# A change to a kernel

A Trainium2 kernel in raw Bass. Each change is traced through the code before it is run; then its result is given, and at the end why.

## The inputs

From the reference program:

~~~python
kernel_name = 'mk_vit_tower_d1_tok_img1024_r4_2e0b2f'
~~~

The reference program's inputs, by name, type and shape:

~~~text
x: float32 [16, 3, 96, 96]
L0_tok_W: float32 [256, 768]
L0_tok_b: float32 [256]
L0_tok_cls_token: float32 [1, 1, 256]
L0_tok_pos_embedding: float32 [1, 37, 256]
L0_attn_wq: float32 [256, 256]
L0_attn_wk: float32 [64, 256]
L0_attn_wv: float32 [64, 256]
L0_attn_wo: float32 [256, 256]
L0_ffn_w_router: float32 [256, 8]
L0_ffn_wi: float32 [8, 256, 1024]
L0_ffn_wo: float32 [8, 1024, 256]
~~~

## The kernel

This version passes the check below. Parts that the changes do not touch are left out, as marked.

~~~python
from contextlib import ExitStack
import numpy as np
import concourse.bass as bass
from concourse import mybir
F32 = mybir.dt.float32
BF16 = mybir.dt.bfloat16
I32 = mybir.dt.int32
U32 = mybir.dt.uint32
ALU = mybir.AluOpType
ACT = mybir.ActivationFunctionType
AX = mybir.AxisListType
P = 128
B, C, IMG, PATCH, D = 16, 3, 96, 16, 256
GRID = IMG // PATCH
S = GRID * GRID + 1
SP = S + 2
N = B * S
NC = -(-N // P)
LAST = N - (NC - 1) * P
KP = C * PATCH * PATCH // P
KD = D // P
NKV, GS, HD = 4, 4, 16
GT = NKV * S
MS = 2 * S
GV = NKV * (HD + 1)
IG = 2
NG = B // IG
BH = B // 2
HALF = N // 2
E, F, TOPK = 8, 1024, 2
FC = F // P
CAP = 192
CR = CAP // 2
WIDTHS = (128, 152, CAP)
BLOCKS = -(-N // CAP)
EROWS = BLOCKS * CAP
EPS = 1e-5
NEG = -1e30
def most_tiles_over():
    best = np.zeros(N * TOPK + 1, int)
    for _ in range(E):
        nxt = best.copy()
        for extra in range(1, BLOCKS):
            need = CAP * extra + 1
            nxt[need:] = np.maximum(nxt[need:], best[:-need] + extra)
        best = nxt
    return int(best[-1])
OVER = most_tiles_over()
OVER += OVER % 2
T_END = E + OVER
ROWS = E * EROWS + (OVER + 1) * CAP
DW = D + 16
EXTRA = {
# ... lines 54 to 65 left out
CHUNK_BANK = [7, 7, 0, 1, 7]
C_IDENT = 0
C_AMASK = C_IDENT + P
C_GMASK = C_AMASK + GT
C_VMASK = C_GMASK + NKV
C_UPPER = C_VMASK + 2 * NKV
C_EXPERT = C_UPPER + P
C_BASE = C_EXPERT + E
C_LIMIT = C_BASE + E
C_TILE = C_LIMIT + BLOCKS - 1
C_END = C_TILE + OVER
# ... lines 77 to 91 left out
def position_rows():
    n = np.arange(N)
    rows = np.zeros((3, SP, N + 2), np.float32)
    for s in range(S):
        rows[:, s, :N] = n % S == s
    rows[:, S, :N] = n % S != 0
    rows[:, S + 1, :N] = n % S == 0
    rows[1:, :, N] = -1
    rows[2:, :, N + 1] = -1
    return rows.reshape(3 * SP, N + 2)
def rows_of(c):
    return P if c < NC - 1 else LAST
def images_of(c):
    return -(-(c * P + rows_of(c)) // (IG * S))
def vit_block(nc, patches, w_tok, embeddings, wq, wk, wv, wo, w_router, wi, w2, consts, pos_rows, out):
    ctx = ExitStack()
    with ctx:
        def sb(name, shape, dt=F32):
            return ctx.enter_context(nc.sbuf_tensor(name, shape, dt))
        def sem(name):
            return ctx.enter_context(nc.semaphore(name))
        rows = nc.dram_tensor("rows", [ROWS, DW], F32, kind="Internal").ap()
        patches_sb = sb("patches_sb", [P, KP, N])
        w_tok_sb = sb("w_tok_sb", [P, KP, D])
        pos_rows_sb = sb("pos_rows_sb", [3 * SP, N + 2])
        pos_rows_bf = sb("pos_rows_bf", [3 * SP, N], BF16)
        pos_sb = sb("pos_sb", [3 * SP, D])
        pos_bf = sb("pos_bf", [3 * SP, D], BF16)
        pos_part = sb("pos_part", [3 * SP, D], BF16)
        cst = sb("cst", [P, C_END])
        wq_sb = sb("wq_sb", [P, KD, 2, P])
        wk_sb = sb("wk_sb", [P, KD, 2, NKV * HD])
        wv_sb = sb("wv_sb", [P, KD, NKV * HD])
        wo_sb = sb("wo_sb", [P, 2, D])
        wr_sb = sb("wr_sb", [P, KD, E])
        wr_mean = sb("wr_mean", [P, E])
        wr_c = sb("wr_c", [P, KD, E])
        amask = sb("amask", [P, GT], BF16)
        ident_bf = sb("ident_bf", [P, P], BF16)
        upper_bf = sb("upper_bf", [P, P], BF16)
        ones_bf = sb("ones_bf", [P, P], BF16)
        mean_of = sb("mean_of", [P, P])
        half = sb("half", [P, 1])
        spare = sb("spare", [CR, 2, DW])
        h = sb("h", [P, NC, D])
        xn = sb("xn", [P, NC, D])
        xr = sb("xr", [P, NC, TOPK, DW])
        xnT = sb("xnT", [P, KD, N])
        stats = sb("stats", [P, NC, 6])
        mv = sb("mv", [P, NC, 2])
        var = sb("var", [P, NC, 2])
        root = sb("root", [P, NC])
        newton = sb("newton", [P, NC])
        shift_n = sb("shift_n", [P, NC])
        rstd = sb("rstd", [P, NC])
        twice = sb("twice", [P, KD, B, 2, S])
        qT = sb("qT", [P, B, 2, S])
        kbd = sb("kbd", [P, B, NKV, S])
        vbd = sb("vbd", [MS, B, 2, NKV, HD + 1])
        top = sb("top", [MS, 2, 2, IG * NKV])
        prob = sb("prob", [MS, 2, 2, IG * NKV, S])
        probT = sb("probT", [MS, IG, 4 * MS])
        rsum = sb("rsum", [MS, 4 * NKV])
        ctxn = sb("ctxn", [MS, IG, 2 * NKV * HD])
        ctxT = sb("ctxT", [P, 2, N])
        best = sb("best", [P, NC, 8])
        best_at = sb("best_at", [P, NC, 8], U32)
        neg_top = sb("neg_top", [P, NC])
        ex = sb("ex", [P, NC, 8])
        den = sb("den", [P, NC])
        mask = sb("mask", [P, NC, TOPK, E])
        both = sb("both", [P, NC, E], BF16)
        base_bf = sb("base_bf", [1, E], BF16)
        place_k = sb("place_k", [P, NC, TOPK, E])
        slot_f = sb("slot_f", [P, NC, TOPK])
        slot = sb("slot", [P, NC, TOPK], I32)
        beyond = sb("beyond", [1, E, BLOCKS - 1])
        used = sb("used", [1, E])
        end = sb("end", [1, E])
        ended = sb("ended", [1, OVER, E])
        begun = sb("begun", [1, OVER, E])
        o_expert = sb("o_expert", [1, OVER])
        o_block = sb("o_block", [1, OVER])
        o_row = sb("o_row", [1, OVER])
        over_tab = sb("over_tab", [1, 2, OVER], I32)
        over_any = sb("over_any", [1, 1], I32)
        past = sb("past", [1, len(WIDTHS) - 1, E])
        width_of = sb("width_of", [1, E], I32)
        wi_sb = sb("wi_sb", [P, 2, KD, F])
        w2_sb = sb("w2_sb", [P, 2, FC, D])
        x_sb = sb("x_sb", [CR, 2, 2, DW])
        to = sb("to", [CR, 2], I32)
        row_gate = sb("row_gate", [CR, 2])
        x_T = sb("x_T", [P, KD, CAP])
        hidT = sb("hidT", [P, FC, CAP])
        yT = sb("yT", [P, KD, CAP])
        y_sb = sb("y_sb", [CR, 2, D])
        ident = cst[:, C_IDENT:C_IDENT + P]
        ps = ctx.enter_context(nc.psum_tensor("ps", [P, 8, 512], F32))
        UP, DOWN, XT, YO = 0, 4, 6, 7
        pos_in = sem("pos_in")
        patch_in = [sem(f"patch_in{k}") for k in range(KP)]
        pos_ready = sem("pos_ready")
        const_in = sem("const_in")
        attn_in = sem("attn_in")
        wi_in = [sem(f"wi_in{i}") for i in range(2)]
        w2_in = [sem(f"w2_in{i}") for i in range(2)]
        cleared = sem("cleared")
        rows_ready = sem("rows_ready")
        const_ready = sem("const_ready")
        tok_done = sem("tok_done")
        h_ready = sem("h_ready")
        stats_ready = sem("stats_ready")
        root_ready = sem("root_ready")
        xn_ready = sem("xn_ready")
        xnT_done = sem("xnT_done")
        xnT_ready = sem("xnT_ready")
        twice_ready = sem("twice_ready")
        q_done = sem("q_done")
        q_ready = sem("q_ready")
        k_done = sem("k_done")
        k_ready = sem("k_ready")
        v_done = sem("v_done")
        v_ready = sem("v_ready")
        s_done = sem("s_done")
        top_ready = sem("top_ready")
        shifted = sem("shifted")
        p_ready = sem("p_ready")
        pT_done = sem("pT_done")
        pT_ready = sem("pT_ready")
        c_done = sem("c_done")
        rsum_ready = sem("rsum_ready")
        ctxn_ready = sem("ctxn_ready")
        cT_done = sem("cT_done")
        ctxT_ready = sem("ctxT_ready")
        wo_done = sem("wo_done")
        stats2_ready = sem("stats2_ready")
        root2_ready = sem("root2_ready")
        xn2_ready = sem("xn2_ready")
        h2_ready = sem("h2_ready")
        h2T_done = sem("h2T_done")
        h2T_ready = sem("h2T_ready")
        colsum_done = sem("colsum_done")
        logits_done = sem("logits_done")
        norm_ready = sem("norm_ready")
        neg_ready = sem("neg_ready")
        ex_ready = sem("ex_ready")
        both_ready = sem("both_ready")
        rank_done = sem("rank_done")
        place_ready = sem("place_ready")
        slots_ready = sem("slots_ready")
        over_ready = sem("over_ready")
        width_ready = sem("width_ready")
        scattered = sem("scattered")
        x_in = [sem(f"x_in{i}") for i in range(2)]
        gates_ready = sem("gates_ready")
        to_ready = sem("to_ready")
        xT_done = sem("xT_done")
        xT_ready = sem("xT_ready")
        up_done = sem("up_done")
        hid_ready = sem("hid_ready")
        down_done = sem("down_done")
        yT_ready = sem("yT_ready")
        yo_done = sem("yo_done")
        y_ready = sem("y_ready")
        y_out = sem("y_out")
        gate_ready = sem("gate_ready")
        out_begun = sem("out_begun")
        step = sem("step")
        pool_step = sem("pool_step")
        block = ctx.enter_context(nc.Block())
        def over(eng):
            eng.wait_ge(over_ready, 1)
            return eng.value_load(over_any[0:1, 0:1], min_val=0, max_val=OVER) > 0
        @block.sync
        def _(sp):
            for k in range(KP):
                sp.dma_start(w_tok_sb[:, k, :], w_tok[:, k, :]).then_inc(patch_in[k], 16)
                sp.dma_start(patches_sb[:, k, :], patches[:, k, :]).then_inc(patch_in[k], 16)
            sp.dma_start(cst[:, :], consts).then_inc(const_in, 16)
            for i in range(2):
                sp.dma_start(wk_sb[:, :, i, :], wk).then_inc(attn_in, 16)
            sp.dma_start(wq_sb[:, :, :, :], wq).then_inc(attn_in, 16)
            sp.dma_start(wv_sb[:, :, :], wv).then_inc(attn_in, 16)
            sp.dma_start(wo_sb[:, :, :], wo).then_inc(attn_in, 16)
            sp.dma_start(wr_sb[:, :, :], w_router.rearrange("(k p) e -> p k e", p=P)).then_inc(attn_in, 16)
            sp.wait_ge(cleared, 1)
            sp.dma_start(rows.rearrange("(n p r) d -> p n (r d)", p=CR, r=2),
                         spare[:, :, :].rearrange("p r d -> p (r d)").unsqueeze(1)
                         .to_broadcast([CR, ROWS // CAP, 2 * DW])).then_inc(rows_ready, 16)
            def load_wi(e, i):
                sp.dma_start(wi_sb[:, i, :, :],
                             wi[bass.ds(e, 1), :, :].rearrange("a (k p) f -> p (a k) f", p=P)
                             ).then_inc(wi_in[i], 16)
            def load_w2(e, i):
                sp.dma_start(w2_sb[:, i, :, :].rearrange("p k d -> p (k d)"),
                             w2[bass.ds(e, 1), :, :].rearrange("a (p k) d -> p (a k d)", p=P)
                             ).then_inc(w2_in[i], 16)
            def load_x(row, i):
                sp.dma_start(x_sb[:, i, :, :], rows[bass.ds(row, CAP), :].rearrange("(p r) d -> p r d", r=2)
                             ).then_inc(x_in[i], 16)
            def load_tile(t, i, row, e):
                sp.wait_ge(up_done, FC // 2 * (t - 1))
                load_wi(e, i)
                sp.wait_ge(down_done, t - 1)
                load_w2(e, i)
                sp.wait_ge(xT_done, t - 1)
                sp.wait_ge(to_ready, t - 1)
                load_x(row, i)
            for i in range(2):
                load_wi(i, i)
                load_w2(i, i)
            sp.dma_start(out[N:N + CAP, :].rearrange("(p r) d -> p r d", r=2), spare[:, :, 0:D]).then_inc(out_begun, 16)
            for c in range(NC):
                n = rows_of(c)
                sp.wait_ge(h2_ready, c + 1)
                sp.dma_start(out[c * P:c * P + n, :], h[0:n, c, :]).then_inc(out_begun, 16)
            sp.wait_ge(scattered, 16 * TOPK * NC)
            for i in range(2):
                load_x(i * EROWS, i)
            with sp.Fori(1, E // 2) as k:
                for i in range(2):
                    t = 2 * k + i
                    load_tile(t, i, t * EROWS, t)
            with sp.If(over(sp)):
                with sp.Fori(E // 2, T_END // 2) as k:
                    for i in range(2):
                        t = 2 * k + i
                        e = sp.value_load(over_tab[0:1, 0, bass.ds(t - E, 1)], min_val=0, max_val=E - 1)
                        row = sp.value_load(over_tab[0:1, 1, bass.ds(t - E, 1)], min_val=0, max_val=ROWS - CAP)
                        load_tile(t, i, row, e)
                sp.wait_ge(y_out, 32 * T_END)
            sp.wait_ge(y_out, 32 * E)
        @block.gpsimd
        def _(pool):
            steps = [0]
            def chain(ins):
                steps[0] += 1
                ins.then_inc(pool_step, 1)
                pool.wait_ge(pool_step, steps[0])
            chain(pool.memset(spare[:, :, :], 0.0))
            pool.iota(spare[:, :, D:D + 1].bitcast(I32), [[1, 2], [0, 1]], base=N,
                      channel_multiplier=2).then_inc(cleared, 1)
            chain(pool.memset(xr[:, :, :, D:DW], 0.0))
            pool.iota(xr[:, :, :, D:D + 1].bitcast(I32), [[P, NC], [0, TOPK], [0, 1]], base=0,
                      channel_multiplier=1).then_inc(rows_ready, 1)
            chain(pool.memset(half[:, :], -0.5))
            def root_of(c, wanted, ready):
                n = rows_of(c)
                pool.wait_ge(wanted, c + 1)
                pool.tensor_tensor(root[0:n, c:c + 1], var[0:n, c, 0:1], half[0:n, :], ALU.pow).then_inc(ready, 1)
            def scatter(c):
                n = rows_of(c)
                pool.wait_ge(xn2_ready, c + 1)
                pool.wait_ge(gate_ready, c + 1)
                pool.wait_ge(slots_ready, c + 1)
                for j in range(TOPK):
                    pool.indirect_dma_start(
                        out=rows, out_offset=bass.IndirectOffsetOnAxis(ap=slot[0:n, c, j:j + 1], axis=0),
                        in_=xr[0:n, c, j, :], in_offset=None).then_inc(scattered, 16)
            for c in range(NC):
                root_of(c, stats_ready, root_ready)
            root_of(0, stats2_ready, root2_ready)
            pool.wait_ge(rows_ready, 16 + 1)
            scatter(0)
            root_of(1, stats2_ready, root2_ready)
            scatter(1)
            root_of(2, stats2_ready, root2_ready)
            root_of(3, stats2_ready, root2_ready)
            root_of(4, stats2_ready, root2_ready)
            scatter(2)
            scatter(3)
            scatter(4)
            def results(t):
                pool.wait_ge(y_ready, t + 1)
                if not (isinstance(t, int) and t == 0):
                    pool.wait_ge(y_out, 32 * t)
                pool.nop(nofuse=True)
                for r in range(2):
                    pool.indirect_dma_start(
                        out=out, out_offset=bass.IndirectOffsetOnAxis(ap=to[:, r:r + 1], axis=0),
                        in_=y_sb[:, r, :], in_offset=None, compute_op=ALU.add).then_inc(y_out, 16)
            pool.wait_ge(out_begun, 16 * (NC + 1))
            results(0)
            with pool.Fori(1, E) as t:
                results(t)
            with pool.If(over(pool)):
                with pool.Fori(E, T_END) as t:
                    results(t)
        @block.scalar
        def _(act):
            def first_rows(c):
                n = rows_of(c)
                act.wait_ge(tok_done, c + 1)
                act.activation(h[0:n, c, :], ps[0:n, c, 0:D], ACT.Copy).then_inc(h_ready, 1)
            def first_T(c):
                n = rows_of(c)
                act.wait_ge(xnT_done, c + 1)
                act.activation(xnT[:, :, c * P:c * P + n],
                               ps[:, 5 + c % 2, 0:KD * n].rearrange("p (k n) -> p k n", k=KD),
                               ACT.Copy).then_inc(xnT_ready, 1)
            def keys(j):
                act.wait_ge(k_done, j + 1)
                for g in range(NKV):
                    act.activation(kbd[:, BH * j:BH * j + BH, g, :],
                                   ps[:, 3 * j, 0:HALF].rearrange("p (b t) -> p b t", t=S), ACT.Copy,
                                   scale=cst[:, C_GMASK + g:C_GMASK + g + 1]).then_inc(k_ready, 1)
            def queries(j):
                for m in range(2):
                    act.wait_ge(q_done, 2 * j + m + 1)
                    act.activation(qT[:, BH * j:BH * j + BH, m, :],
                                   ps[:, (1, 4)[j] + m, 0:HALF].rearrange("p (b s) -> p b s", s=S),
                                   ACT.Copy).then_inc(q_ready, 1)
            def exps(i):
                act.wait_ge(shifted, i + 1)
                act.activation(prob[:, i % 2, :, :, :], prob[:, i % 2, :, :, :], ACT.Exp,
                               scale=HD ** -0.5).then_inc(p_ready, 1)
            def probs_out(i):
                for b in range(IG):
                    act.wait_ge(pT_done, 2 * i + b + 1)
                    act.activation(probT[:, b, :], ps[0:MS, 4 + b, 0:4 * MS], ACT.Copy).then_inc(pT_ready, 1)
            def context_out(i):
                act.wait_ge(cT_done, i + 1)
                act.activation(
                    ctxT[:, :, i * IG * S:(i + 1) * IG * S].rearrange("p m (b s) -> p b m s", s=S),
                    ps[:, 6, IG * 2 * GV:IG * 2 * GV + IG * MS].rearrange("p (b m s) -> p b m s", b=IG, m=2),
                    ACT.Copy).then_inc(ctxT_ready, 1)
            def extra(i, at):
                for stage, c in EXTRA.get((i, at), ()):
                    n = rows_of(c)
                    bank = CHUNK_BANK[c]
                    if stage == "X":
                        act.wait_ge(h2T_done, c + 1)
                        act.activation(xnT[:, :, c * P:c * P + n],
                                       ps[:, bank, D:D + KD * n].rearrange("p (k n) -> p k n", k=KD),
                                       ACT.Copy).then_inc(h2T_ready, 1)
                    if stage == "R":
                        act.wait_ge(neg_ready, c + 1)
                        act.activation(ex[0:n, c, :], best[0:n, c, :], ACT.Exp, bias=neg_top[0:n, c:c + 1],
                                       scale=rstd[0:n, c:c + 1], accum_out=den[0:n, c:c + 1]).then_inc(ex_ready, 1)
                        act.wait_ge(norm_ready, c + 1)
                        act.activation(xr[0:n, c, :, 0:D], h[0:n, c, :].unsqueeze(1).to_broadcast([n, TOPK, D]),
                                       ACT.Identity, bias=shift_n[0:n, c:c + 1],
                                       scale=rstd[0:n, c:c + 1]).then_inc(xn2_ready, 1)
            act.dma_start(pos_sb[:, :], embeddings).then_inc(pos_in, 16)
            act.dma_start(pos_rows_sb[:, :], pos_rows).then_inc(pos_in, 16)
            first_rows(0)
            first_rows(1)
            first_rows(2)
            first_rows(3)
            first_T(0)
            first_T(1)
            first_T(2)
            first_rows(4)
            act.wait_ge(const_in, 16)
            keys(0)
            queries(0)
            first_T(3)
            first_T(4)
            exps(0)
            keys(1)
            queries(1)
            probs_out(0)
            exps(1)
            for i in range(NG):
                extra(i, "a")
                if i + 1 < NG:
                    probs_out(i + 1)
                context_out(i)
                if i + 2 < NG:
                    exps(i + 2)
                extra(i, "b")
            def hidden(t):
                for q in range(FC // 2):
                    act.wait_ge(up_done, FC // 2 * t + q + 1)
                    act.activation(hidT[:, 2 * q:2 * q + 2, :],
                                   ps[:, UP + q, 0:2 * CAP].rearrange("p (k n) -> p k n", k=2),
                                   ACT.Gelu_apprx_tanh).then_inc(hid_ready, 1)
            with act.Fori(0, E) as t:
                hidden(t)
            with act.If(over(act)):
                with act.Fori(E, T_END) as t:
                    hidden(t)
        @block.vector
        def _(dve):
            steps = [0]
            def chain(ins):
                dve.wait_ge(step, counted(ins))
            def counted(ins):
                steps[0] += 1
                ins.then_inc(step, 1)
                return steps[0]
# ... lines 484 to 494 left out
            def moments(c, ready):
                n = rows_of(c)
                chain(dve.bn_stats(stats[0:n, c, :], h[0:n, c, :]))
                chain(dve.bn_aggr(mv[0:n, c, :], stats[0:n, c, :]))
                dve.tensor_scalar(var[0:n, c, 0:1], mv[0:n, c, 1:2], EPS, None, ALU.add).then_inc(ready, 1)
                dve.tensor_scalar(var[0:n, c, 1:2], mv[0:n, c, 1:2], EPS, -0.5, ALU.add, ALU.mult).then_inc(step, 1)
                steps[0] += 1
            def normalise(c, wanted, dst, src, ready):
                n = rows_of(c)
                r, w = root[0:n, c:c + 1], newton[0:n, c:c + 1]
                dve.wait_ge(wanted, c + 1)
                dve.wait_ge(step, steps[0])
                chain(dve.tensor_scalar(w, r, var[0:n, c, 1:2], r, ALU.mult, ALU.mult))
                chain(dve.tensor_scalar(rstd[0:n, c:c + 1], w, 1.5, r, ALU.add, ALU.mult))
                dve.tensor_scalar(dst, src, mv[0:n, c, 0:1], rstd[0:n, c:c + 1],
                                  ALU.subtract, ALU.mult).then_inc(ready, 1)
            def doubled(j):
                for i in range(2):
                    dve.tensor_copy(
                        twice[:, :, BH * j:BH * j + BH, i, :],
                        xnT[:, :, j * HALF:(j + 1) * HALF].rearrange("p k (b s) -> p k b s", s=S)
                    ).then_inc(twice_ready, 1)
            vmask = cst[0:MS, C_VMASK:C_VMASK + 2 * NKV].rearrange("p (q g) -> p q g", q=2)
            def values(j):
                dve.wait_ge(v_done, j + 1)
                for pair in range(2):
                    dve.tensor_tensor(
                        vbd[:, BH * j:BH * j + BH, pair, :, 0:HD],
                        ps[0:MS, 7 - j, :].rearrange("p (b g d) -> p b g d", g=NKV, d=HD),
                        vmask[:, pair, :].unsqueeze(1).unsqueeze(3).to_broadcast([MS, BH, NKV, HD]),
                        ALU.mult).then_inc(v_ready, 1)
            def first_norm(c):
                n = rows_of(c)
                normalise(c, root_ready, xn[0:n, c, :], h[0:n, c, :], xn_ready)
# ... lines 529 to 547 left out
            def shift(i):
                par = i % 2
                sc = ps[0:MS, 2 * par:2 * par + 2, 0:IG * GT].rearrange("p m (g t) -> p m g t", t=S)
                dve.wait_ge(s_done, 2 * (i + 1))
                dve.tensor_reduce(top[:, par, :, :], sc, AX.X, ALU.max).then_inc(top_ready, 1)
                dve.wait_ge(top_ready, i + 1)
                if i >= 2:
                    dve.wait_ge(pT_done, 2 * (i - 1))
                dve.tensor_tensor(prob[:, par, :, :, :], sc,
                                  top[:, par, :, :].unsqueeze(3).to_broadcast([MS, 2, IG * NKV, S]),
                                  ALU.subtract).then_inc(shifted, 1)
            def context(i):
                dve.wait_ge(c_done, i + 1)
                acc = ps[0:MS, 6, 0:IG * 2 * GV].rearrange("p (r d) -> p r d", d=HD + 1)
                dve.reciprocal(rsum[:, :], acc[:, :, HD]).then_inc(rsum_ready, 1)
                dve.wait_ge(rsum_ready, i + 1)
                dve.tensor_tensor(ctxn[:, :, :].rearrange("p b (r d) -> p (b r) d", d=HD), acc[:, :, 0:HD],
                                  rsum[:, :].unsqueeze(2).to_broadcast([MS, 4 * NKV, HD]),
                                  ALU.mult).then_inc(ctxn_ready, 1)
# ... lines 567 to 573 left out
                                          ALU.add).then_inc(h2_ready, 1)
                    if stage == "M":
                        dve.wait_ge(h2_ready, c + 1)
                        moments(c, stats2_ready)
                    if stage == "R":
                        col = slice(c, c + 1)
                        dve.wait_ge(logits_done, c + 1)
                        logits = ps[0:n, bank, 0:E]
                        found = counted(dve.max(best[0:n, c, :], logits))
                        dve.wait_ge(root2_ready, c + 1)
                        bent = counted(dve.tensor_scalar(newton[0:n, col], root[0:n, col], var[0:n, c, 1:2],
                                                         root[0:n, col], ALU.mult, ALU.mult))
                        dve.wait_ge(step, found)
                        placed = counted(dve.max_index(best_at[0:n, c, :], best[0:n, c, :], logits))
                        dve.wait_ge(step, bent)
                        scaled = counted(dve.tensor_scalar(rstd[0:n, col], newton[0:n, col], 1.5, root[0:n, col],
                                                           ALU.add, ALU.mult))
                        dve.wait_ge(step, placed)
                        masked = counted(dve.tensor_tensor(
                            mask[0:n, c, :, :],
                            cst[0:n, C_EXPERT:C_EXPERT + E].unsqueeze(1).to_broadcast([n, TOPK, E]),
                            best_at[0:n, c, 0:TOPK].unsqueeze(2).to_broadcast([n, TOPK, E]), ALU.is_equal))
                        dve.wait_ge(step, scaled)
                        dve.tensor_scalar(neg_top[0:n, col], best[0:n, c, 0:1], rstd[0:n, col], -1.0,
                                          ALU.mult, ALU.mult).then_inc(neg_ready, 1)
                        dve.wait_ge(step, masked)
                        dve.tensor_tensor(both[0:n, c, :], mask[0:n, c, 0, :], mask[0:n, c, 1, :],
                                          ALU.add).then_inc(both_ready, 1)
                        dve.tensor_scalar(shift_n[0:n, col], mv[0:n, c, 0:1], rstd[0:n, col], -1.0,
                                          ALU.mult, ALU.mult).then_inc(norm_ready, 1)
                    if stage == "K":
                        dve.wait_ge(rank_done, c + 1)
                        dve.tensor_tensor(
                            place_k[0:n, c, :, :], mask[0:n, c, :, :],
                            ps[0:n, bank, 16:16 + E].unsqueeze(1).to_broadcast([n, TOPK, E]),
                            ALU.mult).then_inc(place_ready, 1)
                        dve.wait_ge(ex_ready, c + 1)
                        turned = counted(dve.reciprocal(den[0:n, c:c + 1], den[0:n, c:c + 1]))
                        dve.wait_ge(place_ready, c + 1)
                        summed = counted(dve.tensor_reduce(slot_f[0:n, c, :], place_k[0:n, c, :, :], AX.X, ALU.add))
                        dve.wait_ge(step, turned)
                        dve.tensor_scalar(xr[0:n, c, :, D + 1], ex[0:n, c, 0:TOPK], den[0:n, c:c + 1], None,
                                          ALU.mult).then_inc(gate_ready, 1)
                        dve.wait_ge(step, summed)
                        dve.tensor_copy(slot[0:n, c, :], slot_f[0:n, c, :]).then_inc(slots_ready, 1)
            values(0)
            dve.wait_ge(xnT_ready, NC)
            doubled(1)
            shift(0)
            values(1)
            shift(1)
            dve.wait_ge(colsum_done, 1)
            chain(dve.tensor_copy(wr_mean[:, :], ps[:, 7, 0:E]))
            dve.tensor_tensor(wr_c[:, :, :], wr_sb[:, :, :], wr_mean[:, :].unsqueeze(1).to_broadcast([P, KD, E]),
                              ALU.subtract).then_inc(const_ready, 1)
            for i in range(NG):
                context(i)
                extra(i, "a")
                if i + 2 < NG:
                    shift(i + 2)
                extra(i, "b")
            count = ps[0:1, CHUNK_BANK[NC - 1], 32:32 + E]
            for w in range(len(WIDTHS) - 1):
                enough = counted(dve.tensor_scalar(past[:, w, :], count, float(WIDTHS[w]), None, ALU.is_gt))
            dve.wait_ge(step, enough)
            dve.tensor_tensor(width_of[:, :], past[:, 0, :], past[:, 1, :], ALU.add).then_inc(width_ready, 1)
            chain(dve.tensor_tensor(
                beyond[:, :, :], count.unsqueeze(2).to_broadcast([1, E, BLOCKS - 1]),
                cst[0:1, C_LIMIT:C_LIMIT + BLOCKS - 1].unsqueeze(1).to_broadcast([1, E, BLOCKS - 1]), ALU.is_gt))
            chain(dve.tensor_reduce(used[:, :], beyond[:, :, :], AX.X, ALU.add))
            chain(dve.tensor_tensor_scan(end[:, :], used[:, :], used[:, :], 0.0, ALU.add, ALU.max))
            j_of = cst[0:1, C_TILE:C_TILE + OVER]
            ends = end[:, :].unsqueeze(1).to_broadcast([1, OVER, E])
            chain(dve.tensor_tensor(ended[:, :, :], ends, j_of.unsqueeze(2).to_broadcast([1, OVER, E]), ALU.is_le))
            chain(dve.tensor_reduce(o_expert[:, :], ended[:, :, :], AX.X, ALU.add))
            chain(dve.tensor_tensor(begun[:, :, :], ended[:, :, :], ends, ALU.mult))
            chain(dve.tensor_reduce(o_block[:, :], begun[:, :, :], AX.X, ALU.max))
            chain(dve.tensor_tensor(o_block[:, :], j_of, o_block[:, :], ALU.subtract))
            chain(dve.tensor_scalar(o_block[:, :], o_block[:, :], 1.0, float(CAP), ALU.add, ALU.mult))
            chain(dve.scalar_tensor_tensor(o_row[:, :], o_expert[:, :], float(EROWS), o_block[:, :],
                                           ALU.mult, ALU.add))
            dve.tensor_scalar(over_tab[:, 0, :], o_expert[:, :], float(E - 1), None, ALU.min)
            chain(dve.tensor_copy(over_tab[:, 1, :], o_row[:, :]))
            dve.tensor_copy(over_any[:, :], end[:, E - 1:E]).then_inc(over_ready, 1)
            def rows_T(t):
                dve.wait_ge(xT_done, t + 1)
                dve.tensor_copy(x_T[:, :, :],
                                ps[:, XT, 0:KD * CAP].rearrange("p (k n) -> p k n", k=KD)).then_inc(xT_ready, 1)
            def targets(t, i):
                if not (isinstance(t, int) and t == 0):
                    dve.wait_ge(y_out, 32 * t)
                dve.tensor_copy(row_gate[:, :], x_sb[:, i, :, D + 1]).then_inc(gates_ready, 1)
                dve.tensor_copy(to[:, :], x_sb[:, i, :, D].bitcast(I32)).then_inc(to_ready, 1)
            def result(t):
                dve.wait_ge(down_done, t + 1)
                dve.tensor_copy(yT[:, :, :], ps[:, DOWN:DOWN + KD, 0:CAP]).then_inc(yT_ready, 1)
                dve.wait_ge(yo_done, t + 1)
                if not (isinstance(t, int) and t == 0):
                    dve.wait_ge(y_out, 32 * t)
                dve.wait_ge(gates_ready, t + 1)
                dve.tensor_tensor(y_sb[:, :, :], ps[0:CR, YO, :].rearrange("p (r d) -> p r d", r=2),
                                  row_gate[:, :].unsqueeze(2).to_broadcast([CR, 2, D]),
                                  ALU.mult).then_inc(y_ready, 1)
            def tile(t, i):
                rows_T(t + 1)
                targets(t, i)
                result(t)
            rows_T(0)
            tile(0, 0)
            with dve.Fori(1, E // 2) as k:
                tile(2 * k - 1, 1)
                tile(2 * k, 0)
            targets(E - 1, 1)
            result(E - 1)
            with dve.If(over(dve)):
                rows_T(E)
                tile(E, 0)
                with dve.Fori(E // 2 + 1, T_END // 2) as k:
                    tile(2 * k - 1, 1)
                    tile(2 * k, 0)
                targets(T_END - 1, 1)
                result(T_END - 1)
        @block.tensor
        def _(pe):
            def embed(c, k):
                n = rows_of(c)
                pe.matmul(ps[0:n, c, 0:D], patches_sb[:, k, c * P:c * P + n], w_tok_sb[:, k, :],
                          start=(k == 0), stop=False)
                if k == KP - 1:
                    pe.matmul(ps[0:n, c, 0:D], pos_rows_bf[:, c * P:c * P + n], pos_bf[:, :],
                              start=False, stop=True).then_inc(tok_done, 1)
            def first_T(c):
                n = rows_of(c)
                pe.wait_ge(xn_ready, c + 1)
                if c >= 2:
                    pe.wait_ge(xnT_ready, c - 1)
                for k in range(KD):
                    mm = pe.transpose(ps[:, 5 + c % 2, k * n:(k + 1) * n], xn[0:n, c, k * P:(k + 1) * P],
                                      ident[0:n, 0:n])
                mm.then_inc(xnT_done, 1)
            pe.wait_ge(const_ready, 1)
            for k in range(KP):
                pe.wait_ge(patch_in[k], 32)
                if k == KP - 1:
                    pe.wait_ge(pos_ready, 2)
                for c in range(2):
                    embed(c, k)
            for k in range(KP):
                embed(2, k)
            pe.wait_ge(const_in, 16)
            for k in range(KP):
                embed(3, k)
            first_T(0)
            first_T(1)
            for k in range(KP):
                embed(4, k)
                if k == KP // 2:
                    first_T(2)
            def project(j):
                for k in range(KD):
                    mm = pe.matmul(ps[:, 3 * j, 0:HALF], wk_sb[:, k, :, :].rearrange("p i f -> p (i f)"),
                                   xnT[:, k, j * HALF:(j + 1) * HALF], start=(k == 0), stop=(k == KD - 1))
                mm.then_inc(k_done, 1)
                for m in range(2):
                    for k in range(KD):
                        mm = pe.matmul(ps[:, (1, 4)[j] + m, 0:HALF], wq_sb[:, k, m, :],
                                       xnT[:, k, j * HALF:(j + 1) * HALF], start=(k == 0), stop=(k == KD - 1))
                    mm.then_inc(q_done, 1)
            def values(j):
                pe.wait_ge(twice_ready, 2 * (j + 1))
                for b in range(BH):
                    for k in range(KD):
                        mm = pe.matmul(ps[0:MS, 7 - j, b * NKV * HD:(b + 1) * NKV * HD],
                                       twice[:, k, BH * j + b, :, :].rearrange("p i s -> p (i s)"),
                                       wv_sb[:, k, :], start=(k == 0), stop=(k == KD - 1))
                mm.then_inc(v_done, 1)
            pe.wait_ge(attn_in, 96)
            pe.wait_ge(xnT_ready, 3)
            pe.wait_ge(h_ready, 3)
            def scores(i, m):
                for b in range(IG):
                    dst = ps[0:MS, 2 * (i % 2) + m, b * GT:(b + 1) * GT]
                    pe.matmul(dst, ident_bf[0:MS, 0:MS], amask[0:MS, :], start=True, stop=False)
                    mm = pe.matmul(
                        dst, qT[m * 64:m * 64 + 64, IG * i + b, :, :].rearrange("p m s -> p (m s)"),
                        kbd[m * 64:m * 64 + 64, IG * i + b, :, :].rearrange("p g t -> p (g t)"),
                        start=False, stop=True)
                mm.then_inc(s_done, 1)
            def probs_T(i):
                pe.wait_ge(p_ready, i + 1)
                if i >= 1:
                    pe.wait_ge(pT_ready, 2 * i)
                for b in range(IG):
                    for m in range(2):
                        for g in range(2):
                            n = (2 * m + g) * MS
                            src = prob[:, i % 2, m, b * NKV + 2 * g:b * NKV + 2 * g + 2, :]
                            mm = pe.transpose(ps[0:MS, 4 + b, n:n + MS], src.rearrange("p g t -> p (g t)"),
                                              ident[0:MS, 0:MS])
                    mm.then_inc(pT_done, 1)
            def context(i):
                if i >= 1:
                    pe.wait_ge(ctxT_ready, i)
                for b in range(IG):
                    pe.wait_ge(pT_ready, 2 * i + b + 1)
                    for m in range(2):
                        r = b * 2 + m
                        for g in range(2):
                            mm = pe.matmul(ps[0:MS, 6, r * GV:(r + 1) * GV],
                                           probT[:, b, (2 * m + g) * MS:(2 * m + g + 1) * MS],
                                           vbd[:, IG * i + b, g, :, :].rearrange("p g d -> p (g d)"),
                                           start=(g == 0), stop=(g == 1))
                mm.then_inc(c_done, 1)
            def context_T(i):
                pe.wait_ge(ctxn_ready, i + 1)
                for b in range(IG):
                    at = IG * 2 * GV + b * MS
                    mm = pe.transpose(ps[:, 6, at:at + MS], ctxn[:, b, :], ident[0:MS, 0:MS])
                mm.then_inc(cT_done, 1)
# ... lines 793 to 870 left out
            def rows_T(t, i, k):
                pe.wait_ge(x_in[i], 16 * (k + 1))
                if not (isinstance(t, int) and t == 0):
                    pe.wait_ge(xT_ready, t)
                for m in range(KD):
                    for r in range(2):
                        at = m * CAP + r * CR
                        mm = pe.transpose(ps[:, XT, at:at + CR], x_sb[:, i, r, m * P:(m + 1) * P],
                                          ident[0:CR, 0:CR])
                mm.then_inc(xT_done, 1)
            def width(e):
                return pe.value_load(width_of[0:1, bass.ds(e, 1)], min_val=0, max_val=len(WIDTHS) - 1)
            def by_width(w, product):
                if w is None:
                    product(CR)
                    return
                with pe.If(w > 1):
                    product(WIDTHS[2] // 2)
                with pe.Else():
                    with pe.If(w > 0):
                        product(WIDTHS[1] // 2)
                    with pe.Else():
                        product(WIDTHS[0] // 2)
            def up(t, i, w):
                def product(n):
                    for q in range(FC // 2):
                        if not (isinstance(t, int) and t == 0):
                            pe.wait_ge(hid_ready, FC // 2 * (t - 1) + q + 1)
                        for f in (2 * q, 2 * q + 1):
                            dst = ps[:, UP + q, (f % 2) * CAP:(f % 2 + 1) * CAP].rearrange("p (r n) -> p r n", r=2)
                            for k in range(KD):
                                mm = pe.matmul(dst[:, :, 0:n], wi_sb[:, i, k, f::FC],
                                               x_T[:, k, :].rearrange("p (r n) -> p r n", r=2)[:, :, 0:n],
                                               start=(k == 0), stop=(k == KD - 1))
                        mm.then_inc(up_done, 1)
                by_width(w, product)
            def down(t, i, w):
                def product(n):
                    for f in range(FC):
                        if f % 2 == 0:
                            pe.wait_ge(hid_ready, FC // 2 * t + f // 2 + 1)
                        for k in range(KD):
                            dst = ps[:, DOWN + k, 0:CAP].rearrange("p (r n) -> p r n", r=2)
                            mm = pe.matmul(dst[:, :, 0:n], w2_sb[:, i, f, k * P:(k + 1) * P],
                                           hidT[:, f, :].rearrange("p (r n) -> p r n", r=2)[:, :, 0:n],
                                           start=(f == 0), stop=(f == FC - 1))
                    mm.then_inc(down_done, 1)
                by_width(w, product)
            def result_T(t):
                pe.wait_ge(yT_ready, t + 1)
                if not (isinstance(t, int) and t == 0):
                    pe.wait_ge(y_ready, t)
                for r in range(2):
                    for k in range(KD):
                        at = r * D + k * P
                        mm = pe.transpose(ps[0:CR, YO, at:at + P], yT[:, k, r * CR:(r + 1) * CR], ident)
                mm.then_inc(yo_done, 1)
            def start(t, i, k, w):
                rows_T(t, i, k)
                pe.wait_ge(wi_in[i], 16 * (k + 1))
                pe.wait_ge(xT_ready, t + 1)
                up(t, i, w)
            def tile(t, i, k, k_next, sized):
                rows_T(t + 1, 1 - i, k_next)
                w = width(t) if sized else None
                pe.wait_ge(w2_in[i], 16 * (k + 1))
                down(t, i, w)
                w = width(t + 1) if sized else None
                pe.wait_ge(wi_in[1 - i], 16 * (k_next + 1))
                pe.wait_ge(xT_ready, t + 2)
                up(t + 1, 1 - i, w)
                result_T(t)
            def finish(t, i, k, w):
                pe.wait_ge(w2_in[i], 16 * (k + 1))
                down(t, i, w)
                result_T(t)
            def tiles(first, end, sized):
                tile(first, 0, first // 2, first // 2, sized)
                with pe.Fori(first // 2 + 1, end // 2) as k:
                    tile(2 * k - 1, 1, k - 1, k, sized)
                    tile(2 * k, 0, k, k, sized)
            pe.wait_ge(width_ready, 1)
            start(0, 0, 0, width(0))
            tiles(0, E, True)
            finish(E - 1, 1, E // 2 - 1, width(E - 1))
            with pe.If(over(pe)):
                start(E, 0, E // 2, None)
                tiles(E, T_END, False)
                finish(T_END - 1, 1, T_END // 2 - 1, None)
def kernel(x, L0_tok_W, L0_tok_b, L0_tok_cls_token, L0_tok_pos_embedding, L0_attn_wq, L0_attn_wk, L0_attn_wv,
           L0_attn_wo, L0_ffn_w_router, L0_ffn_wi, L0_ffn_wo):
    import concourse.bacc as bacc
    from concourse.bass_utils import run_bass_kernel_spmd
    x, w, wq, wk, wv, wo = (np.asarray(a) for a in (x, L0_tok_W, L0_attn_wq, L0_attn_wk, L0_attn_wv, L0_attn_wo))
# ... lines 965 to 967 left out
    def by_partition(a):
        return np.ascontiguousarray(a.reshape(a.shape[0] // P, P, -1).transpose(1, 0, 2))
# ... lines 970 to 973 left out
    arrays = {
        "patches": by_partition(patches), "w_tok": by_partition(w.T), "embeddings": np.tile(embeddings, (3, 1)),
# ... lines 976 to 981 left out
    args = [nc.dram_tensor(f"in_{n}", a.shape, mybir.dt.from_np(a.dtype), kind="ExternalInput").ap()
            for n, a in arrays.items()]
    out = nc.dram_tensor("out", (N + CAP, D), F32, kind="ExternalOutput").ap()
    vit_block(nc, *args, out)
    r = run_bass_kernel_spmd(nc, [{f"in_{n}": a for n, a in arrays.items()}], core_ids=[0])
    return r.results[0]["out"][:N].reshape(B, S, D)
~~~

## The check

Each version is built for the chip and then run in the instruction-level simulator with its race detector on. The run must end, and the outputs must be finite and agree with the reference within bounds. A version can fail by a data race, a semaphore race, a deadlock, NaN or inf, wrong values, a read of memory that it has not written, or a refusal by the build. The simulator fills memory that was never written with NaN and refuses most reads of bytes that still belong to an earlier tile. The race detector takes semaphore waits and drains, with what follows from them, as order. Queue order serves between TensorE's matmuls and transposes, except in the row-tile case below; on another engine it does not order a compute instruction's write after an earlier compute instruction's read, whatever the distance. It also counts as data races, when nothing orders them, two engines on one PSUM bank and 32-partition quadrant, reads included; two matmuls from different row tiles of one tiling mode into one bank and quadrant; and two Pool instructions in which different Q7 cores both read or both write the same 16 partitions, the cores being counted from each operand's start partition. A wait on an engine's compute instruction covers its earlier compute instructions. Most reads of SBUF or PSUM bytes last written under another tensor's name are refused, padding included.

## Change 1, to the kernel above

~~~diff
--- before.py
+++ after.py
@@ -180,7 +180,7 @@
         wi_sb = sb("wi_sb", [P, 2, KD, F])
         w2_sb = sb("w2_sb", [P, 2, FC, D])
         x_sb = sb("x_sb", [CR, 2, 2, DW])
-        to = sb("to", [CR, 2], I32)
+        to = sb("to", [CR, 2, 2], I32)
         row_gate = sb("row_gate", [CR, 2])
         x_T = sb("x_T", [P, KD, CAP])
         hidT = sb("hidT", [P, FC, CAP])
@@ -293,11 +293,11 @@
             def load_tile(t, i, row, e):
                 sp.wait_ge(up_done, FC // 2 * (t - 1))
                 load_wi(e, i)
-                sp.wait_ge(down_done, t - 1)
-                load_w2(e, i)
                 sp.wait_ge(xT_done, t - 1)
                 sp.wait_ge(to_ready, t - 1)
                 load_x(row, i)
+                sp.wait_ge(down_done, t - 1)
+                load_w2(e, i)
             for i in range(2):
                 load_wi(i, i)
                 load_w2(i, i)
@@ -362,22 +362,25 @@
             scatter(2)
             scatter(3)
             scatter(4)
-            def results(t):
+            def results(t, i):
                 pool.wait_ge(y_ready, t + 1)
                 if not (isinstance(t, int) and t == 0):
                     pool.wait_ge(y_out, 32 * t)
                 pool.nop(nofuse=True)
                 for r in range(2):
                     pool.indirect_dma_start(
-                        out=out, out_offset=bass.IndirectOffsetOnAxis(ap=to[:, r:r + 1], axis=0),
+                        out=out, out_offset=bass.IndirectOffsetOnAxis(ap=to[:, i, r:r + 1], axis=0),
                         in_=y_sb[:, r, :], in_offset=None, compute_op=ALU.add).then_inc(y_out, 16)
             pool.wait_ge(out_begun, 16 * (NC + 1))
-            results(0)
-            with pool.Fori(1, E) as t:
-                results(t)
+            results(0, 0)
+            with pool.Fori(1, E // 2) as k:
+                results(2 * k - 1, 1)
+                results(2 * k, 0)
+            results(E - 1, 1)
             with pool.If(over(pool)):
-                with pool.Fori(E, T_END) as t:
-                    results(t)
+                with pool.Fori(E // 2, T_END // 2) as k:
+                    results(2 * k, 0)
+                    results(2 * k + 1, 1)
         @block.scalar
         def _(act):
             def first_rows(c):
@@ -660,10 +663,10 @@
                 dve.tensor_copy(x_T[:, :, :],
                                 ps[:, XT, 0:KD * CAP].rearrange("p (k n) -> p k n", k=KD)).then_inc(xT_ready, 1)
             def targets(t, i):
-                if not (isinstance(t, int) and t == 0):
-                    dve.wait_ge(y_out, 32 * t)
+                if not (isinstance(t, int) and t < 2):
+                    dve.wait_ge(y_out, 32 * (t - 1))
                 dve.tensor_copy(row_gate[:, :], x_sb[:, i, :, D + 1]).then_inc(gates_ready, 1)
-                dve.tensor_copy(to[:, :], x_sb[:, i, :, D].bitcast(I32)).then_inc(to_ready, 1)
+                dve.tensor_copy(to[:, i, :], x_sb[:, i, :, D].bitcast(I32)).then_inc(to_ready, 1)
             def result(t):
                 dve.wait_ge(down_done, t + 1)
                 dve.tensor_copy(yT[:, :, :], ps[:, DOWN:DOWN + KD, 0:CAP]).then_inc(yT_ready, 1)
@@ -678,21 +681,24 @@
                 rows_T(t + 1)
                 targets(t, i)
                 result(t)
+            def last_tile(t):
+                targets(t, 1)
+                result(t)
             rows_T(0)
             tile(0, 0)
-            with dve.Fori(1, E // 2) as k:
-                tile(2 * k - 1, 1)
+            tile(1, 1)
+            with dve.Fori(1, E // 2 - 1) as k:
                 tile(2 * k, 0)
-            targets(E - 1, 1)
-            result(E - 1)
+                tile(2 * k + 1, 1)
+            tile(E - 2, 0)
+            last_tile(E - 1)
             with dve.If(over(dve)):
                 rows_T(E)
-                tile(E, 0)
-                with dve.Fori(E // 2 + 1, T_END // 2) as k:
-                    tile(2 * k - 1, 1)
+                with dve.Fori(E // 2, T_END // 2 - 1) as k:
                     tile(2 * k, 0)
-                targets(T_END - 1, 1)
-                result(T_END - 1)
+                    tile(2 * k + 1, 1)
+                tile(T_END - 2, 0)
+                last_tile(T_END - 1)
         @block.tensor
         def _(pe):
             def embed(c, k):
~~~

### Trace

1. Hunks in order.
 - `to` grows from [CR, 2] to [CR, 2, 2] I32: 8 more bytes per partition.
 - `load_tile`: the `xT_done`/`to_ready` waits and `load_x` move ahead of the `down_done` wait and `load_w2`.
 - Pool `results(t, i)`: reads `to[:, i, r:r + 1]`; loops step by pairs with literal i.
 - DVE `targets`: the `y_out` wait drops from `32 * t` to `32 * (t - 1)`, and is skipped for integer t < 2; it writes `to[:, i, :]`. `row_gate` stays [CR, 2].
 - DVE tile loops regrouped: tiles 0 and 1 peeled, pairs (2k, 2k+1), then E-2 and E-1; likewise for the overflow tiles.

2. Constants. N = 16 * 37 = 592, CAP = 192, BLOCKS = 4, CR = 96. One extra tile costs 193 rows, two 385, three 577; 1184 rows allow six single extras (1158), so OVER = 6 and T_END = 14.

3. Do the loops still visit every tile once, with the right parity?
 - DVE: tiles 0 and 1; `dve.Fori(1, E // 2 - 1)` gives k = 1, 2, so tiles 2, 3, 4, 5; then `tile(E - 2, 0)` = 6 and `last_tile(E - 1)` = 7. `rows_T` runs for 0, then 1 to 7, eight calls.
 - Overflow: `rows_T(8)`, k = 4, 5 gives tiles 8 to 11, then 12, then 13.
 - Pool: `results(0, 0)`, k = 1..3 gives 1 to 6 with i = 1, 0, then `results(7, 1)`; overflow k = 4..6 gives 8 to 13.
 Index i equals t % 2 on both engines, so each `results(t)` reads the half that `targets(t)` wrote.

4. Is each `to` half written before the scatter reads it, and free before it is rewritten? `results(t)` waits `y_ready >= t + 1`, an increment of the DVE multiply issued after the `to` copy, and a wait on an engine's compute instruction covers its earlier compute instructions. For reuse, `targets(2)` waits `y_out >= 32`, and only the two DMAs of tile 0 can supply the first 32, because `results(1)` itself waits `y_out >= 32` before issuing. `targets(7)` waits 192 = tiles 0 to 5, and its half was last read by tile 5. The Trainium skill's DMA page says that only the full increment means all data has landed; the two DMAs of a tile share the semaphore, but 32 is the full count of both. That use of `to` holds, and so does this semaphore.

5. SP reorder. Load of tile 2: `up_done >= 4`, `load_wi`, `xT_done >= 1`, `to_ready >= 1`, `load_x`, then `down_done >= 1`, `load_w2`. Could this hang? `to_ready` 1 comes from `targets(0)`, which follows `rows_T(0)` and `rows_T(1)` on DVE; those need only x tiles 0 and 1, loaded before the loop. `down_done` 1 needs w2 tile 0, also preloaded. For a middle tile, 5: `to_ready >= 4` needs `targets(3)`, which needs `rows_T(4)` and `y_out >= 64`; none needs w2 of tile 5. No cycle. Overwriting `x_sb` half i for tile t follows `targets(t - 2)` and the transposes of t - 2 through those two waits, and `w2_sb` is still guarded by `down_done`.

6. `y_sb`: `result(t)` still has `dve.wait_ge(y_out, 32 * t)` before the multiply writes `y_sb`, so the scatter of t - 1 is finished there. That placement comes after `targets(t)`, however, so it cannot serve anything that `targets(t)` writes.

7. `row_gate` has one copy only. Readers and writers:
 - writer: `dve.tensor_copy(row_gate[:, :], x_sb[:, i, :, D + 1]).then_inc(gates_ready, 1)` in `targets(t)`;
 - reader: the multiply in `result(t)`, `row_gate[:, :].unsqueeze(2).to_broadcast([CR, 2, D])`, which increments `y_ready`.
 The read of the new gate after its write is closed by `dve.wait_ge(gates_ready, t + 1)`. What orders the write in `targets(t)` after the read in `result(t - 1)`? Before the change, `y_out >= 32 * t` did: it implied `results(t - 1)`, which had waited `y_ready >= t`, the completion of that multiply.

8. First trip, t = 1, after the change. DVE order: `result(0)` ends with the multiply (y_ready becomes 1 on completion); then `tile(1, 1)`: `rows_T(2)` waits `xT_done >= 3` and copies to `x_T`; then `targets(1, 1)`, where `isinstance(t, int) and t < 2` skips the wait; then the copy into `row_gate`. The only wait between the two is `xT_done >= 3`. Does it imply `y_ready >= 1`?
 - PE reaches the third transposes, `rows_T(2)`, in its `tile(1)`, after `result_T(0)`. `result_T(0)` waits `yT_ready >= 1`, an increment of the copy before the multiply, and skips `y_ready` for t = 0. It produces `yo_done` 1, which the multiply waits for, so the multiply comes after it.
 - `rows_T(2)` waits `x_in[0] >= 32` and `xT_ready >= 2`. `xT_ready` 2 is DVE's `rows_T(1)`, earlier than `result(0)`.
 - `x_in[0]` 32 is SP's load of tile 2, which needs `up_done >= 4`, `xT_done >= 1`, `to_ready >= 1` (`targets(0)`), all earlier than the multiply.
 - The up and down products in between depend on `hid_ready`, hence on ACT and PE only.
 PE first waits `y_ready >= 1` in `result_T(1)`, after `rows_T(2)`. Pool's `results(0)` waits it too, but DVE's first look at that count of `y_out` is in `result(1)`, after `targets(1)`.
 So no path exists from the multiply's completion to the write.

9. Middle trip, t = 4. `targets(4)` waits `y_out >= 96`, which is tiles 0 to 2 and implies `y_ready >= 3`; the reader of interest, `result(3)`, gives `y_ready` 4. `rows_T(5)` waits `xT_done >= 6`; PE before that ran `result_T(3)`, which waits `y_ready >= 3`. One short again. Last, t = 7: `last_tile(7)` has no `rows_T`; `targets(7)` waits 192, implying `y_ready >= 6`, while the previous multiply gives 7. One short on every trip.

10. Does DVE queue order close it? The check states that queue order on an engine other than TensorE does not order a compute instruction's write after an earlier compute instruction's read, whatever the distance, so `rows_T`'s copy in between does not help. This agrees with the Trainium skill's VectorE page, where the pipeline DRAIN after an op is not a data fence. The bytes are identical, partitions 0 to 95, the two fp32 gates. The pair is therefore an unordered read and write, present from tile 1 of every run.

11. Remaining places: `to[:, i, r:r + 1]` is a [96, 1] column with partitions on dim 0, legal as before, and 8 bytes per partition is negligible growth.

12. Weighing: `to` got a second copy and its guard was relaxed by one tile, but the same guard also protected `row_gate`, which kept one copy. Loop counts, the SP reorder and the `y_out` counts trace clean, and issued in order the numbers would probably come out right. The forecast is a data race on `row_gate`, between the multiply of `result(0)` and the copy of `targets(1)`, certain on every schedule.

Verdict before the run: it fails with a data race (chance of passing: 4 in 100).

### Result

The version failed with a data race.

~~~text
RaceCondition: Single-core race (core 0)
WRITE(row_gate) without proper synchronization with prior op READ(row_gate) which is DVE instruction #202, but this WRITE is only synchronized with DVE instructions through #201.
Prior Instruction I-1020 : DVE TensorTensor wait:S[gates_ready]>=1 out=[dt.float32@y_sb_set:[[512, 96], [1, 512]]] in=[dt.float32@ps_set+3584:[[4096, 96], [1, 512]], dt.float32@row_gate_set:[[2, 96], [1, 2], [0, 256]]] op=AluOpType.mult  update:S[y_ready]++1
Current Instruction I-1023 : DVE TensorCopy out=[dt.float32@row_gate_set:[[2, 96], [1, 2]]] in=[dt.float32@x_sb_set+801:[[1088, 96], [272, 2]]]  update:S[gates_ready]++1
~~~

## Trying a fix

Steps 7 to 9 found this fault. The message's READ, instruction #202, is the gate multiply of `result(0)`; the WRITE is `targets(1)`'s copy, synchronized only through #201. `row_gate` needs two halves, as `to` has, since restoring `32 * t` would undo the relaxed wait.

~~~diff
--- before.py
+++ after.py
@@ -182,5 +182,5 @@
         x_sb = sb("x_sb", [CR, 2, 2, DW])
         to = sb("to", [CR, 2, 2], I32)
-        row_gate = sb("row_gate", [CR, 2])
+        row_gate = sb("row_gate", [CR, 2, 2])
         x_T = sb("x_T", [P, KD, CAP])
         hidT = sb("hidT", [P, FC, CAP])
@@ -666,7 +666,7 @@
                 if not (isinstance(t, int) and t < 2):
                     dve.wait_ge(y_out, 32 * (t - 1))
-                dve.tensor_copy(row_gate[:, :], x_sb[:, i, :, D + 1]).then_inc(gates_ready, 1)
+                dve.tensor_copy(row_gate[:, i, :], x_sb[:, i, :, D + 1]).then_inc(gates_ready, 1)
                 dve.tensor_copy(to[:, i, :], x_sb[:, i, :, D].bitcast(I32)).then_inc(to_ready, 1)
-            def result(t):
+            def result(t, i):
                 dve.wait_ge(down_done, t + 1)
                 dve.tensor_copy(yT[:, :, :], ps[:, DOWN:DOWN + KD, 0:CAP]).then_inc(yT_ready, 1)
@@ -676,13 +676,13 @@
                 dve.wait_ge(gates_ready, t + 1)
                 dve.tensor_tensor(y_sb[:, :, :], ps[0:CR, YO, :].rearrange("p (r d) -> p r d", r=2),
-                                  row_gate[:, :].unsqueeze(2).to_broadcast([CR, 2, D]),
+                                  row_gate[:, i, :].unsqueeze(2).to_broadcast([CR, 2, D]),
                                   ALU.mult).then_inc(y_ready, 1)
             def tile(t, i):
                 rows_T(t + 1)
                 targets(t, i)
-                result(t)
+                result(t, i)
             def last_tile(t):
                 targets(t, 1)
-                result(t)
+                result(t, 1)
             rows_T(0)
             tile(0, 0)
~~~

For t of 2 and more, `targets(t)` rewrites the gates that `result(t - 2)` read. Its wait for `32 * (t - 1)` covers the scatters of tile t - 2, which followed that multiply. Tiles 0 and 1 use fresh halves. The cost is 8 bytes per partition. `to_ready` counts stay ordered, because `yo_done` implies the `yT` copy, issued after the `to` copy. The remaining risk is a hidden fault in the reordered loads or regrouped loops, which trace clean. Chance of passing: 93 in 100.

The patched version passed the check.

The pass bears the cause out in the simulator: the multiply of `result(0)` and the copy of `targets(1)` now touch different halves of `row_gate`, and the rewrite of a half two tiles later is ordered by the relaxed `y_out` wait. The patched version was not run on a chip. The patch cures the fault and keeps the relaxed `y_out` wait, for 8 more bytes per partition. "`row_gate` needs two halves" is too strong: one copy with a wait for the previous multiply's completion would be ordered too.

## Why change 1 failed

The deciding rule is the check's: on an engine other than TensorE, queue order does not order a compute instruction's write after an earlier compute instruction's read. Before the change, `dve.wait_ge(y_out, 32 * t)` supplied that order, because Pool issued the scatters of tile t - 1 only after `y_ready` had counted that tile's multiply.

What this race would do on a chip was not measured. The Trainium skill's VectorE page measures stale reads after a write, which one intervening Vector op removes. The pair here is a write after a read, so that measurement does not settle it.

The trace in hindsight. Step 8 decided it; step 7 had found the lost guard, and step 9's "one short" recounts correctly. One false word in step 5: "those need only x tiles 0 and 1". PE issues the transposes of `rows_T(1)` after `start(0, 0, 0, width(0))`, so they also stand behind `width_ready` and `wi_in[0]` >= 16; w_i tile 0 is preloaded, so no cycle follows and the conclusion stands. Step 8's "on ACT and PE only" is also false: `down(0)` stands behind `w2_in[0]` >= 16, and `up(1)` behind `wi_in[1]` >= 16 and `xT_ready` >= 2. Those are SP preloads and DVE's `rows_T(1)`, all independent of the multiply, so no path is added. Step 1's "likewise" is loose: the overflow tiles have no peeled first pair, as step 3 counts. The patched version keeps the SP reorder and the halves of `to`, which supports the conclusions of steps 3 to 5 in the simulator.

To carry over. When a wait is relaxed, for instance because one buffer was doubled, list every other access that the same wait ordered, and check that each still has an order or no longer needs one; here `row_gate` kept one copy and lost its only order after the previous tile's read.
